# A change to a kernel

A Trainium2 kernel in raw Bass. Each change is traced through the code before it is run; then its result is given, and at the end why.

## The inputs

From the reference program:

~~~python
kernel_name = 'mk_adj_ffn_d1_adj_r2_9a0968'
~~~

The reference program's inputs, by name, type and shape:

~~~text
x: float32 [512, 128]
adj: int32 [512, 512]
L0_gnn_h_neigh: float32 [512, 128]
L0_gnn_Wq: float32 [128, 128]
L0_gnn_bq: float32 [128]
L0_gnn_Wk: float32 [128, 128]
L0_gnn_bk: float32 [128]
L0_gnn_Wv: float32 [128, 128]
L0_gnn_bv: float32 [128]
L0_gnn_Wo: float32 [128, 128]
L0_gnn_bo: float32 [128]
L0_gnn_E: float32 [2, 128]
L0_ffn_w1s: float32 [255, 128]
L0_ffn_b1s: float32 [255]
L0_ffn_w2s: float32 [255, 128, 128]
L0_ffn_b2s: float32 [255, 128]
~~~

## The kernel

This version passes the check below.

~~~python
from contextlib import ExitStack
import concourse.bass as bass
from concourse import mybir
F32 = mybir.dt.float32
I32 = mybir.dt.int32
F16 = mybir.dt.float16
BF16 = mybir.dt.bfloat16
AX_X = mybir.AxisListType.X
ALU = mybir.AluOpType
ACT = mybir.ActivationFunctionType
P = 128
N_TOK = 512
N_NEIGH = 512
D = 128
HEADS = 8
DH = D // HEADS
TILES = N_TOK // P
NT = N_NEIGH // P
UNITS = TILES * HEADS
DEPTH = 7
LEVELS = DEPTH + 1
NODES = 2 ** LEVELS - 1
NODES_PAD = 2 ** LEVELS
LEAVES = 2 ** DEPTH
LEAF0 = LEAVES - 1
EPS = 1e-5
MASKED = 1e9
SCALE = float(DH) ** -0.5
RING = 4
W2_PARTS = 4
HALF = 4
STEP = 2 * HALF
BY_DVE = (2, 3)
BY_ACT = STEP - sum(BY_DVE)
SUMS = STEP
SUMMED_AFTER = ((), (0, 1), (2,), (3,))
STORED_AFTER = ((), (), (0, 1), (2, 3))
LAG = 2
PARTS = 3
PAIRS = ((0, 0), (0, 1), (0, 2), (1, 0), (1, 1), (2, 0))
STACK = len(PAIRS) * DH
K_RUNS = ((0, 3, 0), (3, 2, 0), (5, 1, 0))
Q_SLICES = ((0, P), (P, N_TOK))
GROUPS = ((0, 2), (2, 4))
TILE_SLICES = tuple((lo // P, hi // P) for lo, hi in Q_SLICES)
Q_RUNS = tuple((r, 1, pair[0]) for r, pair in enumerate(PAIRS))
BIASES = 2 * D + NODES
BV, BO, B1 = 0, D, 2 * D
def list_entries(nc, engine, nodes, at):
    at = nc.s_assert_within(at, 0, TILES * NODES_PAD - STEP,
                            skip_runtime_bounds_check_because="at is a multiple of STEP inside the lists")
    _, found = nc.values_load_multi_w_load_instructions(
        nodes[0:1, bass.ds(at, STEP)], engines=(engine,), min_val=0, max_val=NODES,
        skip_runtime_bounds_check_because="entries are node numbers, NODES past the list's end")
    return found
def list_lengths(nc, engine, entries):
    _, lengths = nc.values_load_multi_w_load_instructions(
        entries[0:1, 0:TILES], engines=(engine,), min_val=STEP, max_val=NODES_PAD)
    return lengths
def tile_turns(nc, eng, lengths, nodes, turn, after):
    start = STEP
    for s in range(TILES):
        end = eng.snap(lengths[s] + start)
        with eng.Fori(start, end, STEP) as e:
            turn(s, list_entries(nc, eng.engine, nodes, e - start + s * NODES_PAD), e)
        after(s, end)
        start = end
def gnn_ffn_kernel(nc, x, adj, neigh_t, w_t, cols, rows, w1_t, w2_t, b2, k_parts, q_parts, x1_rows, out):
    with ExitStack() as ctx:
        def sb(name, shape, dt=F32):
            return ctx.enter_context(nc.sbuf_tensor(name, shape, dt))
        def ps(name):
            return ctx.enter_context(nc.psum_tensor(name, [P, 512], F32))
        def sem(name):
            return ctx.enter_context(nc.semaphore(name))
        def view(tensor, lo, size, dt, pattern, **dims):
            return tensor.rearrange("p a n -> p (a n)").bitcast(dt)[:, lo:lo + size].rearrange(pattern, **dims)
        w2 = sb("w2", [P, NODES_PAD, D])
        x_sb = sb("x_sb", [P, TILES, D])
        mask = sb("mask", [P, TILES, N_NEIGH], BF16)
        msg = sb("msg", [P, N_NEIGH])
        w_sb = sb("w_sb", [P, 4, D])
        col_sb = sb("col_sb", [P, 4])
        row_sb = sb("row_sb", [P, BIASES])
        w1_sb = sb("w1_sb", [P, NODES])
        b2_sb = sb("b2_sb", [P, 2, D])
        ident = sb("ident", [P, P])
        ones_h = sb("ones_h", [P, P], F16)
        before = sb("before", [P, P], F16)
        count_row = sb("count_row", [P, N_TOK], F16)
        tile_row = sb("tile_row", [P, TILES + 1])
        node_col = sb("node_col", [P, 2], F16)
        token_col = sb("token_col", [P, TILES], F16)
        mhalf = sb("mhalf", [P, TILES])
        stats = sb("stats", [P, TILES, 6])
        mv = sb("mv", [P, TILES, 2])
        veps = sb("veps", [P, TILES])
        rstd = sb("rstd", [P, TILES])
        row_pair = sb("row_pair", [P, 2, TILES * D])
        h_sb, o_sb = (row_pair[:, i, :].rearrange("p (t d) -> p t d", d=D) for i in range(2))
        h_t = sb("h_t", [P, N_TOK])
        early = sb("early", [P, 2 * HEADS + PARTS, N_NEIGH], BF16)
        k_st = early[:, 0:HEADS, :]
        q_st = early[:, HEADS:2 * HEADS, :]
        k_p = early[:, 2 * HEADS:, :]
        q_p = sb("q_p", [P, PARTS, N_TOK], BF16)
        v_st = sb("v_st", [P, NT, HEADS, PARTS, DH], BF16)
        prob = sb("prob", [P, RING, N_NEIGH])
        prob_t = sb("prob_t", [P, 2, 2, N_NEIGH], F16)
        negmax = sb("negmax", [P, TILES, HEADS])
        psums = sb("psums", [P, TILES, HEADS])
        live = sb("live", [P, TILES, HEADS])
        o_t = sb("o_t", [P, N_TOK])
        x1 = sb("x1", [P, TILES, D])
        sides = sb("sides", [P, TILES, LEAVES, 2], F16)
        path = sb("path", [P, TILES, NODES_PAD], F16)
        path_s = sb("path_s", [P, TILES, NODES_PAD], F16)
        picked = sb("picked", [P, TILES, LEVELS])
        picked_p = sb("picked_p", [P, TILES, PARTS, LEVELS], BF16)
        weight_s = sb("weight_s", [P, TILES, LEVELS])
        leaf_count = sb("leaf_count", [P, P], F16)
        pos = sb("pos", [P, TILES])
        from_tile = sb("from_tile", [P, TILES, TILES + 1], F16)
        coef = sb("coef", [P, TILES, NODES_PAD])
        turned_up = sb("turned_up", [1, TILES], I32)
        scaled_sb = sb("scaled_sb", [P, BY_ACT, D])
        active_h = sb("active_h", [P, 2, TILES], F16)
        active = sb("active", [P, 2 * TILES])
        rank = sb("rank", [P, 2 * TILES])
        counts_sb = sb("counts_sb", [P, 2, TILES + 1])
        entries = sb("entries", [1, TILES], I32)
        token_s = sb("token_s", [P, TILES], I32)
        adj_sb = prob[:].bitcast(I32)
        k_f, q_f, v_f = o_t[:], x1[:].rearrange("p t d -> p (t d)"), o_sb[:].rearrange("p t d -> p (t d)")
        perm = view(prob[:], 0, TILES * N_TOK, F16, "p (t s) -> p t s", s=N_TOK)
        chosen = view(prob[:], TILES * N_TOK, 2 * TILES * NODES_PAD, F16, "p (c k) -> p c k", c=2)
        nodes = view(row_pair[0:1], 0, TILES * NODES_PAD, I32, "p (a n) -> p (a n)", a=1)
        scores_b = view(mask[:], 0, TILES * NODES_PAD, F32, "p (t n) -> p t n", n=NODES_PAD)
        prod = prob_t[:].rearrange("p a b n -> p (a b n)").bitcast(F32).rearrange("p (t n) -> p t n", n=NODES_PAD)
        coef_t = prod.rearrange("p t n -> p (t n)").rearrange("p (c n) -> p c n", c=2)
        h_p = view(q_p[:], 0, TILES * 2 * D, F16, "p (t i d) -> p t i d", i=2, d=D)
        place_l = o_t[:].rearrange("p (t n) -> p t n", n=LEAVES)
        hs_t = msg
        acc = view(early[:], 0, (SUMS + 1) * TILES * D, F32, "p (j t d) -> p j t d", t=TILES, d=D)
        result = x1
        s_ps = ctx.enter_context(nc.psum_tensor("s_ps", [P, 4, 512], F32))
        score_ps = [s_ps[:, i, :] for i in range(2)]
        o_ps = [s_ps[:, 2 + i, 0:HEADS * PARTS * DH] for i in range(2)]
        turn_ps = [ps(f"turn_ps{i}") for i in range(2)]
        aux_ps = ps("aux_ps")
        misc_ps = ps("misc_ps")
        product_ps = [[s_ps[:, j, 0:D] for j in range(HALF)],
                      [b[:, 0:D] for b in (turn_ps[0], turn_ps[1], aux_ps, misc_ps)]]
        x_in, adj_in, w_in, neigh_in = sem("x_in"), sem("adj_in"), sem("w_in"), sem("neigh_in")
        col_in, row_in, b2_zero, b2_in, w1_in = (
            sem("col_in"), sem("row_in"), sem("b2_zero"), sem("b2_in"), sem("w1_in"))
        w2_in = [sem(f"w2_in{i}") for i in range(W2_PARTS)]
        consts, consts2, msg_ready, mask_ready = sem("consts"), sem("consts2"), sem("msg_ready"), sem("mask_ready")
        veps_ready, rstd_ready, h_ready, ht_ready = (
            sem("veps_ready"), sem("rstd_ready"), sem("h_ready"), sem("ht_ready"))
        x_biased, k_split, v_split = sem("x_biased"), sem("k_split"), sem("v_split")
        q_split, q_done, q_stacked = ([sem(f"{what}{i}") for i in range(len(Q_SLICES))]
                                      for what in ("q_split", "q_done", "q_stacked"))
        k_done, h_turned, v_done = sem("k_done"), sem("h_turned"), sem("v_done")
        k_out, q_out, k_stacked = sem("k_out"), sem("q_out"), sem("k_stacked")
        scored, masked, exped, turned, hi_moved, lo_moved, summed = (
            sem("scored"), sem("masked"), sem("exped"), sem("turned"), sem("hi_moved"), sem("lo_moved"),
            sem("summed"))
        o_moved = sem("o_moved")
        vstep = sem("vstep")
        live_ready, o_ready, o_turned, ot_ready, projected, x1_ready = (
            sem("live_ready"), sem("o_ready"), sem("o_turned"), sem("ot_ready"), sem("projected"), sem("x1_ready"))
        h_split, x1_out, node_scored, path_ready, leaves_counted, leaf_count_ready = (
            sem("h_split"), sem("x1_out"), sem("node_scored"), sem("path_ready"), sem("leaves_counted"),
            sem("leaf_count_ready"))
        placed, perm_ready, path_sorted, path_s_ready, h_sorted, hs_ready = (
            sem("placed"), sem("perm_ready"), sem("path_sorted"), sem("path_s_ready"), sem("h_sorted"),
            sem("hs_ready"))
        pos_ready, counts_moved, tokens_moved = sem("pos_ready"), sem("counts_moved"), sem("tokens_moved")
        tokens_sorted, counted, active_ready, ranked, chosen_ready, listed, lists_ready = (
            sem("tokens_sorted"), sem("counted"), sem("active_ready"), sem("ranked"), sem("chosen_ready"),
            sem("listed"), sem("lists_ready"))
        picked_ready, weighted, picked_split, weight_sorted, coef_ready, coef_turned, coef_t_ready = (
            sem("picked_ready"), sem("weighted"), sem("picked_split"), sem("weight_sorted"), sem("coef_ready"),
            sem("coef_turned"), sem("coef_t_ready"))
        x1_sorted, biased, bias_moved, acc_zero = (
            sem("x1_sorted"), sem("biased"), sem("bias_moved"), sem("acc_zero"))
        multiplied, multiplied_last, added, scaled, pooled = (
            [sem(f"{what}{half}") for half in range(2)]
            for what in ("multiplied", "multiplied_last", "added", "scaled", "pooled"))
        tile_done, stored = sem("tile_done"), sem("stored")
        block = ctx.enter_context(nc.Block())
        def stack(eng, dst, src, runs, stacked, lo=0, hi=512):
            parts = src.rearrange("i (c h) n -> (i c) h n", h=HEADS)
            for r, n, i in runs:
                eng.dma_start(dst[r * DH:(r + n) * DH, :, lo:hi], parts[i * DH:(i + n) * DH, :, lo:hi]).then_inc(stacked, 16)
        def by_act(half):
            first = (HALF - BY_DVE[0]) * half
            return [(first + j - BY_DVE[half], j) for j in range(BY_DVE[half], HALF)]
        @block.sync
        def _(sp):
            sp.dma_start(msg[:], neigh_t).then_inc(neigh_in, 16)
            sp.dma_start(x_sb[:], x.rearrange("(t p) d -> p t d", p=P)).then_inc(x_in, 16)
            sp.dma_start(adj_sb, adj.rearrange("(t p) n -> p t n", p=P)).then_inc(adj_in, 16)
            sp.wait_ge(k_split, 2 * PARTS)
            sp.dma_start(k_parts.rearrange("i p n -> p i n"), k_p[:]).then_inc(k_out, 16)
            for i, (lo, hi) in enumerate(Q_SLICES):
                sp.wait_ge(q_split[i], 2 * PARTS)
                sp.dma_start(q_parts.rearrange("i p n -> p i n")[:, :, lo:hi], q_p[:, :, lo:hi]).then_inc(q_out, 16)
                if i == 0:
                    sp.wait_ge(k_out, 16)
                    stack(sp, k_st, k_parts, K_RUNS, k_stacked)
                sp.wait_ge(q_out, 16 * (i + 1))
                stack(sp, q_st, q_parts, Q_RUNS, q_stacked[i], lo, hi)
            sp.wait_ge(k_stacked, 16 * len(K_RUNS))
            sp.wait_ge(b2_zero, 1)
            sp.dma_start(b2_sb[:, 0, :], b2[0:P, :]).then_inc(b2_in, 16)
            sp.dma_start(b2_sb[0:NODES - P, 1, :], b2[P:NODES, :]).then_inc(b2_in, 16)
            per = NODES_PAD // W2_PARTS
            for i in range(W2_PARTS):
                n0, n1 = i * per, min((i + 1) * per, NODES)
                sp.dma_start(w2[:, n0:n1, :], w2_t[:, n0 * D:n1 * D].rearrange("p (n o) -> p n o", o=D)
                             ).then_inc(w2_in[i], 16)
        @block.gpsimd
        def _(pool):
            nc.gpsimd.memset(ident[:], 0.0).then_inc(consts, 1)
            nc.gpsimd.memset(mhalf[:], -0.5).then_inc(consts, 1)
            pool.wait_ge(consts, 1)
            nc.gpsimd.affine_select(out=ident[:], in_=ident[:], compare_op=ALU.not_equal, fill=1.0,
                                    base=0, pattern=[[-1, P]], channel_multiplier=1).then_inc(consts, 1)
            nc.gpsimd.memset(b2_sb[:], 0.0).then_inc(b2_zero, 1)
            pool.wait_ge(consts, 3)
            for i, (t0, t1) in enumerate(TILE_SLICES):
                pool.wait_ge(veps_ready, i + 1)
                nc.gpsimd.tensor_tensor(rstd[:, t0:t1], veps[:, t0:t1], mhalf[:, t0:t1], ALU.pow
                                        ).then_inc(rstd_ready, 1)
            pool.wait_ge(row_in, 16)
            pool.wait_ge(h_ready, 2)
            nc.gpsimd.tensor_tensor(x_sb[:], x_sb[:], row_sb[:, BO:BO + D].unsqueeze(1).to_broadcast([P, TILES, D]),
                                    ALU.add).then_inc(x_biased, 1)
            for i in range(PARTS - 1):
                pool.wait_ge(v_split, 2 * i + 2)
                nc.gpsimd.tensor_tensor(v_f.rearrange("p (a c) -> p a c", c=DH),
                                        v_f.rearrange("p (a c) -> p a c", c=DH),
                                        v_st[:, :, :, i, :].rearrange("p m h c -> p (m h) c"),
                                        ALU.subtract).then_inc(v_split, 1)
            nc.gpsimd.memset(ones_h[:], 1.0).then_inc(consts2, 1)
            nc.gpsimd.memset(w2[:, NODES:NODES_PAD, :], 0.0).then_inc(consts2, 1)
            nc.gpsimd.memset(path[:], 0.0).then_inc(consts2, 1)
            nc.gpsimd.memset(before[:], 1.0).then_inc(consts2, 1)
            pool.wait_ge(consts2, 4)
            nc.gpsimd.memset(path[:, :, 0:1], 1.0).then_inc(consts2, 1)
            nc.gpsimd.affine_select(out=before[:], in_=before[:], compare_op=ALU.is_gt, fill=0.0,
                                    base=0, pattern=[[1, P]], channel_multiplier=-1).then_inc(consts2, 1)
            nc.gpsimd.iota(count_row[:], [[1, N_TOK]], base=0, channel_multiplier=0,
                           allow_small_or_imprecise_dtypes=True).then_inc(consts2, 1)
            nc.gpsimd.iota(tile_row[:], [[P, TILES + 1]], base=0, channel_multiplier=0,
                           allow_small_or_imprecise_dtypes=True).then_inc(consts2, 1)
            nc.gpsimd.iota(node_col[:], [[P, 2]], base=-NODES, channel_multiplier=1,
                           allow_small_or_imprecise_dtypes=True).then_inc(consts2, 1)
            nc.gpsimd.iota(token_col[:], [[P, TILES]], base=0, channel_multiplier=1,
                           allow_small_or_imprecise_dtypes=True).then_inc(consts2, 1)
            for i, (t0, t1) in enumerate(GROUPS):
                pool.wait_ge(veps_ready, 3 + i)
                nc.gpsimd.tensor_tensor(rstd[:, t0:t1], veps[:, t0:t1], mhalf[:, t0:t1], ALU.pow
                                        ).then_inc(rstd_ready, 1)
            pool.wait_ge(summed, UNITS)
            pool.wait_ge(lo_moved, UNITS)
            for i in range(len(Q_SLICES)):
                pool.wait_ge(q_stacked[i], 16 * len(Q_RUNS))
            pool.wait_ge(k_out, 16)
            nc.gpsimd.memset(acc[:, 1:SUMS], 0.0).then_inc(acc_zero, 1)
            for half in range(2):
                pool.sem_inc(pooled[half], STEP)
            pool.wait_ge(x1_out, 16)
            pool.wait_ge(tokens_moved, 1)
            for t in range(TILES):
                nc.gpsimd.indirect_dma_start(out=acc[:, 0, t, :], out_offset=None, in_=x1_rows,
                                             in_offset=bass.IndirectOffsetOnAxis(ap=token_s[:, t:t + 1], axis=0)
                                             ).then_inc(x1_sorted, 16)
            pool.wait_ge(lists_ready, 2)
            pool.wait_ge(acc_zero, 1)
            def pool_up(s, found, e):
                for half in range(2):
                    pool.wait_ge(scaled[half], e + STEP)
                    pool.wait_ge(pooled[half], e)
                    for i, j in by_act(half):
                        mine = acc[:, half * HALF + j, s, :]
                        ins = nc.gpsimd.tensor_tensor(mine, mine, scaled_sb[:, i, :], ALU.add)
                    ins.then_inc(pooled[half], STEP)
            def store(s, end):
                for tile in STORED_AFTER[s]:
                    pool.wait_ge(tile_done, tile + 1)
                    nc.gpsimd.indirect_dma_start(out=out, out_offset=bass.IndirectOffsetOnAxis(
                        ap=token_s[:, tile:tile + 1], axis=0), in_=result[:, tile, :], in_offset=None
                                                 ).then_inc(stored, 16)
            tile_turns(nc, pool, list_lengths(nc, pool.engine, entries), nodes, pool_up, store)
            pool.wait_ge(stored, 16 * TILES)
        @block.scalar
        def _(act):
            act.dma_start(col_sb[:], cols).then_inc(col_in, 16)
            act.dma_start(w_sb[:], w_t.rearrange("p (m o) -> p m o", m=4)).then_inc(w_in, 16)
            act.preload_act_table(ACT.Exp)
            act.dma_start(row_sb[:], rows.to_broadcast([P, BIASES])).then_inc(row_in, 16)
            act.dma_start(w1_sb[:], w1_t).then_inc(w1_in, 16)
            act.wait_ge(k_done, 1)
            nc.scalar.activation(k_f, aux_ps[:], ACT.Identity, bias=col_sb[:, 1:2]).then_inc(k_split, 1)
            for i in range(PARTS):
                act.wait_ge(k_split, 2 * i + 1)
                nc.scalar.activation(k_p[:, i, :], k_f, ACT.Copy).then_inc(k_split, 1)
            for i in range(PARTS):
                act.wait_ge(v_split, 2 * i + 1)
                nc.scalar.activation(v_st[:, :, :, i, :].rearrange("p m h c -> p (m h) c"),
                                     v_f.rearrange("p (a c) -> p a c", c=DH), ACT.Copy).then_inc(v_split, 1)
            for u in range(UNITS + LAG):
                if u >= LAG:
                    v = u - LAG
                    act.wait_ge(turned, v + 1)
                    if v >= 2:
                        act.wait_ge(summed, v - 1)
                    nc.scalar.activation(prob_t[:, v % 2, 0, :], turn_ps[v % 2][:], ACT.Copy).then_inc(hi_moved, 1)
                if u < UNITS:
                    t, h = divmod(u, HEADS)
                    act.wait_ge(masked, u + 1)
                    nc.scalar.activation(prob[:, u % RING, :], prob[:, u % RING, :], ACT.Exp,
                                         bias=negmax[:, t, h:h + 1], scale=-1.0,
                                         accum_out=psums[:, t, h:h + 1]).then_inc(exped, 1)
            act.preload_act_table(ACT.Gelu)
            for i, (t0, t1) in enumerate(GROUPS):
                act.wait_ge(o_turned, i + 1)
                nc.scalar.activation(o_t[:, t0 * P:t1 * P], turn_ps[i][:, t0 * P:t1 * P], ACT.Copy
                                     ).then_inc(ot_ready, 1)
            act.wait_ge(x1_ready, len(GROUPS))
            act.dma_start(x1_rows.rearrange("(t p) d -> p t d", p=P), x1[:]).then_inc(x1_out, 16)
            for i, (t0, t1) in enumerate(GROUPS):
                act.wait_ge(h_turned, 3 + i)
                nc.scalar.activation(h_t[:, t0 * P:t1 * P], turn_ps[i][:, t0 * P:t1 * P], ACT.Copy
                                     ).then_inc(ht_ready, 1)
            act.wait_ge(picked_ready, 1)
            nc.scalar.activation(picked[:], picked[:], ACT.Abs).then_inc(weighted, 1)
            act.wait_ge(weighted, 1)
            nc.scalar.activation(picked[:], picked[:], ACT.Gelu).then_inc(weighted, 1)
            act.wait_ge(path_sorted, 1)
            nc.scalar.activation(path_s[:], s_ps[:, 2:4, :].rearrange("p b (s n) -> p (b s) n", n=NODES_PAD),
                                 ACT.Copy).then_inc(path_s_ready, 1)
            act.wait_ge(listed, 1)
            nc.scalar.activation(nodes[:], s_ps[0:1, 0:2, :].rearrange("p a n -> p (a n)"), ACT.Copy,
                                 bias=float(NODES)).then_inc(lists_ready, 1)
            act.wait_ge(h_sorted, 1)
            nc.scalar.activation(hs_t[:], turn_ps[1][:], ACT.Copy).then_inc(hs_ready, 1)
            act.wait_ge(lists_ready, 2)
            lengths = list_lengths(nc, act.engine, entries)
            for c in range(2):
                act.wait_ge(coef_turned, c + 1)
                nc.scalar.activation(coef_t[:, c, :], (turn_ps[1], misc_ps)[c][:], ACT.Copy
                                     ).then_inc(coef_t_ready, 1)
            for half in range(2):
                act.sem_inc(scaled[half], STEP)
            def scale(s, found, e):
                for half in range(2):
                    act.wait_ge(multiplied_last[half], e)
                    act.wait_ge(pooled[half], e)
                    for i, j in by_act(half):
                        ins = nc.scalar.activation(scaled_sb[:, i, :], product_ps[half][j], ACT.Copy,
                                                   scale=coef[:, s, bass.ds(found[HALF * half + j], 1)])
                    ins.then_inc(scaled[half], STEP)
            def move_biases(s, end):
                if s < len(GROUPS):
                    t0, t1 = GROUPS[s]
                    act.wait_ge(biased, s + 1)
                    nc.scalar.activation(acc[:, SUMS, t0:t1], misc_ps[:, t0 * D:t1 * D].rearrange(
                        "p (t d) -> p t d", d=D), ACT.Copy).then_inc(bias_moved, 1)
            tile_turns(nc, act, lengths, nodes, scale, move_biases)
        @block.tensor
        def _(pe):
            def transposes(bank, src, done, t0=0, t1=TILES):
                for t in range(t0, t1):
                    last = nc.tensor.transpose(bank[:, t * P:(t + 1) * P], src[:, t, :], ident[:])
                last.then_inc(done, 1)
            pe.wait_ge(consts, 3)
            pe.wait_ge(w_in, 16)
            pe.wait_ge(msg_ready, 1)
            nc.tensor.matmul(aux_ps[:], w_sb[:, 1, :], msg[:], start=True, stop=True).then_inc(k_done, 1)
            for i, ((lo, hi), (t0, t1)) in enumerate(zip(Q_SLICES, TILE_SLICES)):
                pe.wait_ge(h_ready, i + 1)
                transposes(turn_ps[i], h_sb, h_turned, t0, t1)
                if i == 1:
                    for m in range(NT):
                        last = nc.tensor.matmul(turn_ps[0][:, m * D:(m + 1) * D], msg[:, m * P:(m + 1) * P],
                                                w_sb[:, 2, :], start=True, stop=True)
                    last.then_inc(v_done, 1)
                    pe.wait_ge(k_split, 1)
                pe.wait_ge(ht_ready, i + 1)
                nc.tensor.matmul((misc_ps, aux_ps)[i][:, 0:hi - lo], w_sb[:, 0, :], h_t[:, lo:hi],
                                 start=True, stop=True).then_inc(q_done[i], 1)
            def scores(u):
                t, h = divmod(u, HEADS)
                if u >= 2:
                    pe.wait_ge(masked, u - 1)
                if u == HEADS:
                    pe.wait_ge(q_stacked[1], 16 * len(Q_RUNS))
                nc.tensor.matmul(score_ps[u % 2], q_st[0:STACK, h, t * P:(t + 1) * P], k_st[0:STACK, h, :],
                                 start=True, stop=True).then_inc(scored, 1)
            def weighted_values(u):
                t, h = divmod(u, HEADS)
                pe.wait_ge(lo_moved, u + 1)
                if h == 0 and t >= 2:
                    pe.wait_ge(o_moved, t - 1)
                for i in range(2):
                    for m in range(NT):
                        last = nc.tensor.matmul(o_ps[t % 2][:, h * PARTS * DH:(h + 1) * PARTS * DH],
                                                prob_t[:, u % 2, i, m * P:(m + 1) * P],
                                                v_st[:, m, h].rearrange("p i c -> p (i c)"),
                                                start=(i == 0 and m == 0), stop=(i == 1 and m == NT - 1))
                last.then_inc(summed, 1)
            pe.wait_ge(k_stacked, 16 * len(K_RUNS))
            pe.wait_ge(q_stacked[0], 16 * len(Q_RUNS))
            scores(0)
            scores(1)
            for u in range(UNITS):
                if u + 2 < UNITS:
                    scores(u + 2)
                pe.wait_ge(exped, u + 1)
                if u >= 2:
                    pe.wait_ge(lo_moved, u - 1)
                if u == 0:
                    pe.wait_ge(v_split, 1)
                if u == 1:
                    pe.wait_ge(ht_ready, 2)
                for m in range(NT):
                    last = nc.tensor.transpose(turn_ps[u % 2][:, m * P:(m + 1) * P],
                                               prob[:, u % RING, m * P:(m + 1) * P], ident[:])
                last.then_inc(turned, 1)
                if u == LAG:
                    pe.wait_ge(v_split, 2 * PARTS)
                if u >= LAG:
                    weighted_values(u - LAG)
            for u in range(UNITS - LAG, UNITS):
                weighted_values(u)
            for i, (t0, t1) in enumerate(GROUPS):
                pe.wait_ge(o_ready, i + 1)
                transposes(turn_ps[i], o_sb, o_turned, t0, t1)
            for i, (t0, t1) in enumerate(GROUPS):
                pe.wait_ge(ot_ready, i + 1)
                for t in range(t0, t1):
                    last = nc.tensor.matmul((misc_ps, aux_ps)[i][:, t * D:(t + 1) * D], o_t[:, t * P:(t + 1) * P],
                                            w_sb[:, 3, :], start=True, stop=True)
                last.then_inc(projected, 1)
            for i, (t0, t1) in enumerate(GROUPS):
                pe.wait_ge(h_ready, 3 + i)
                transposes(turn_ps[i], h_sb, h_turned, t0, t1)
            pe.wait_ge(w1_in, 16)
            for i, (t0, t1) in enumerate(GROUPS):
                pe.wait_ge(ht_ready, 3 + i)
                for t in range(t0, t1):
                    last = nc.tensor.matmul(s_ps[:, i, (t - t0) * NODES_PAD:(t - t0) * NODES_PAD + NODES],
                                            h_t[:, t * P:(t + 1) * P], w1_sb[:], start=True, stop=True)
                last.then_inc(node_scored, 1)
            pe.wait_ge(consts2, 10)
            pe.wait_ge(path_ready, 1)
            for t in range(TILES):
                last = nc.tensor.matmul(aux_ps[:, 0:1], path[:, t, LEAF0:NODES], ones_h[:, 0:1],
                                        start=(t == 0), stop=(t == TILES - 1))
            last.then_inc(leaves_counted, 1)
            pe.wait_ge(leaf_count_ready, 1)
            for t in range(TILES):
                dst = turn_ps[0][:, t * LEAVES:(t + 1) * LEAVES]
                nc.tensor.matmul(dst, leaf_count[:], before[:], start=True, stop=False)
                for other in range(t):
                    nc.tensor.matmul(dst, ones_h[:], path[:, other, LEAF0:NODES], start=False, stop=False)
                last = nc.tensor.matmul(dst, before[:], path[:, t, LEAF0:NODES], start=False, stop=True)
            last.then_inc(placed, 1)
            def by_order(dst, s, values, stop=True):
                n = len(values(0))
                for t in range(TILES):
                    for i, value in enumerate(values(t)):
                        last = nc.tensor.matmul(dst, perm[:, t, s * P:(s + 1) * P], value,
                                                start=(t == 0 and i == 0), stop=(t == TILES - 1 and i == n - 1))
                return last
            pe.wait_ge(pos_ready, 1)
            for c in range(2):
                for t in range(TILES):
                    last = nc.tensor.matmul(aux_ps[:, c * (TILES + 1):(c + 1) * (TILES + 1)],
                                            path[:, t, c * P:(c + 1) * P], from_tile[:, t, :],
                                            start=(t == 0), stop=(t == TILES - 1))
            last.then_inc(counted, 1)
            pe.wait_ge(active_ready, 1)
            nc.tensor.matmul(misc_ps[:, 0:TILES], before[:], active_h[:, 0, :], start=True, stop=True)
            nc.tensor.matmul(misc_ps[:, TILES:2 * TILES], ones_h[:], active_h[:, 0, :], start=True, stop=False)
            nc.tensor.matmul(misc_ps[:, TILES:2 * TILES], before[:], active_h[:, 1, :], start=False, stop=True)
            for c in range(2):
                last = nc.tensor.matmul(misc_ps[0:1, 2 * TILES:3 * TILES], ones_h[:, 0:1], active_h[:, c, :],
                                        start=(c == 0), stop=(c == 1))
            last.then_inc(ranked, 1)
            pe.wait_ge(perm_ready, 1)
            for s in range(TILES):
                last = by_order(turn_ps[0][:, s:s + 1], s, lambda t: [token_col[:, t:t + 1]])
            last.then_inc(tokens_sorted, 1)
            for s in range(TILES):
                last = by_order(s_ps[:, 2 + s // 2, (s % 2) * NODES_PAD:(s % 2 + 1) * NODES_PAD], s,
                                lambda t: [path[:, t, :]])
            last.then_inc(path_sorted, 1)
            pe.wait_ge(chosen_ready, 1)
            for half in range(2):
                for c in range(2):
                    last = nc.tensor.matmul(s_ps[0:1, half, :], node_col[:, c:c + 1],
                                            chosen[:, c, half * 512:(half + 1) * 512],
                                            start=(c == 0), stop=(c == 1))
            last.then_inc(listed, 1)
            pe.wait_ge(picked_split, 2 * PARTS - 1)
            pe.wait_ge(counts_moved, 1)
            for s in range(TILES):
                last = by_order(aux_ps[:, s * PARTS * LEVELS:(s + 1) * PARTS * LEVELS], s,
                                lambda t: [picked_p[:, t].rearrange("p i l -> p (i l)")])
            last.then_inc(weight_sorted, 1)
            pe.wait_ge(h_split, 2)
            for t in range(TILES):
                for i in range(2):
                    last = nc.tensor.matmul(turn_ps[1][:], h_p[:, t, i, :], perm[:, t, :],
                                            start=(t == 0 and i == 0), stop=(t == TILES - 1 and i == 1))
            last.then_inc(h_sorted, 1)
            for i in range(W2_PARTS):
                pe.wait_ge(w2_in[i], 16)
            pe.wait_ge(b2_in, 32)
            pe.wait_ge(lists_ready, 2)
            lengths = list_lengths(nc, pe.engine, entries)
            pe.wait_ge(tokens_moved, 1)
            pe.wait_ge(hs_ready, 1)
            pe.wait_ge(coef_ready, 1)
            for c in range(2):
                transposes((turn_ps[1], misc_ps)[c], coef[:, :, c * P:(c + 1) * P], coef_turned)
            def products(s, found, e):
                for half in range(2):
                    pe.wait_ge(added[half], e)
                    if (s, half) == (0, 1):
                        pe.wait_ge(coef_t_ready, 2)
                    if half == 1 and 1 <= s <= len(GROUPS):
                        pe.wait_ge(bias_moved, s)
                    for j in range(HALF):
                        if j == BY_DVE[half]:
                            ins.then_inc(multiplied[half], STEP)
                            pe.wait_ge(scaled[half], e)
                        ins = nc.tensor.matmul(product_ps[half][j], hs_t[:, s * P:(s + 1) * P],
                                               w2[:, bass.ds(found[HALF * half + j], 1), :
                                                  ].rearrange("p n o -> p (n o)"), start=True, stop=True)
                    ins.then_inc(multiplied_last[half], STEP)
            def biases(s, end):
                if s < len(GROUPS):
                    pe.wait_ge(scaled[1], end)
                    for tile in range(*GROUPS[s]):
                        for c in range(2):
                            last = nc.tensor.matmul(misc_ps[:, tile * D:(tile + 1) * D],
                                                    coef_t[:, c, tile * P:(tile + 1) * P], b2_sb[:, c, :],
                                                    start=(c == 0), stop=(c == 1))
                    last.then_inc(biased, 1)
            tile_turns(nc, pe, lengths, nodes, products, biases)
        @block.vector
        def _(dve):
            steps = [0]
            def then(ins):
                steps[0] += 1
                ins.then_inc(vstep, 1)
                dve.wait_ge(vstep, steps[0])
            def statistics(src, t0=0, t1=TILES):
                for t in range(t0, t1):
                    ins = nc.vector.bn_stats(stats[:, t, :], src[:, t, :])
                then(ins)
                for t in range(t0, t1):
                    ins = nc.vector.bn_aggr(mv[:, t, :], stats[:, t, :])
                then(ins)
                nc.vector.tensor_scalar(veps[:, t0:t1], mv[:, t0:t1, 1], EPS, None, ALU.add).then_inc(veps_ready, 1)
            def normalise(src, nth, t0=0, t1=TILES):
                dve.wait_ge(rstd_ready, nth)
                for t in range(t0, t1):
                    ins = nc.vector.tensor_scalar(h_sb[:, t, :], src[:, t, :], mv[:, t, 0:1],
                                                  rstd[:, t:t + 1], ALU.subtract, ALU.mult)
                ins.then_inc(h_ready, 1)
            def split(src, parts, done, at=0):
                for i in range(len(parts)):
                    nc.vector.tensor_copy(parts[i], src).then_inc(done, 1)
                    at += 1
                    if i < len(parts) - 1:
                        dve.wait_ge(done, at)
                        nc.vector.tensor_tensor(src, src, parts[i], ALU.subtract).then_inc(done, 1)
                        at += 1
                        dve.wait_ge(done, at)
            for half in range(2):
                dve.sem_inc(added[half], STEP)
            dve.wait_ge(neigh_in, 16)
            dve.wait_ge(col_in, 16)
            nc.vector.tensor_scalar(msg[:], msg[:], col_sb[:, 3:4], None, ALU.add).then_inc(msg_ready, 1)
            dve.wait_ge(x_in, 16)
            for t0, t1 in TILE_SLICES:
                statistics(x_sb, t0, t1)
            def turn_back(i):
                lo, hi = Q_SLICES[i]
                dve.wait_ge(h_turned, i + 1)
                nc.vector.tensor_copy(h_t[:, lo:hi], turn_ps[i][:, lo:hi]).then_inc(ht_ready, 1)
            def key_rest(i):
                dve.wait_ge(k_split, 2 * i + 2)
                nc.vector.tensor_tensor(k_f, k_f, k_p[:, i, :], ALU.subtract).then_inc(k_split, 1)
            def query_parts(i):
                lo, hi = Q_SLICES[i]
                dve.wait_ge(q_done[i], 1)
                nc.vector.tensor_scalar(q_f[:, lo:hi], (misc_ps, aux_ps)[i][:, 0:hi - lo], col_sb[:, 0:1], -SCALE,
                                        ALU.add, ALU.mult).then_inc(q_split[i], 1)
                dve.wait_ge(q_split[i], 1)
                split(q_f[:, lo:hi], [q_p[:, j, lo:hi] for j in range(PARTS)], q_split[i], 1)
            normalise(x_sb, 1, *TILE_SLICES[0])
            key_rest(0)
            turn_back(0)
            normalise(x_sb, 2, *TILE_SLICES[1])
            key_rest(1)
            query_parts(0)
            turn_back(1)
            dve.wait_ge(v_done, 1)
            dve.wait_ge(row_in, 16)
            nc.vector.tensor_tensor(v_f.rearrange("p (m d) -> p m d", d=D),
                                    turn_ps[0][:].rearrange("p (m d) -> p m d", d=D),
                                    row_sb[:, BV:BV + D].unsqueeze(1).to_broadcast([P, NT, D]), ALU.add
                                    ).then_inc(v_split, 1)
            query_parts(1)
            dve.wait_ge(adj_in, 16)
            nc.vector.tensor_scalar(mask[:], adj_sb, 0.0, MASKED, ALU.is_equal, ALU.mult).then_inc(mask_ready, 1)
            dve.wait_ge(mask_ready, 1)
            for u in range(UNITS + LAG):
                if u < UNITS:
                    t, h = divmod(u, HEADS)
                    dve.wait_ge(scored, u + 1)
                    if u >= RING:
                        dve.wait_ge(turned, u - RING + 1)
                    nc.vector.tensor_tensor_reduce(out=prob[:, u % RING, :], in0=score_ps[u % 2],
                                                   in1=mask[:, t, :], scale=1.0, scalar=3.0e38,
                                                   op0=ALU.add, op1=ALU.min,
                                                   accum_out=negmax[:, t, h:h + 1]).then_inc(masked, 1)
                if u >= LAG:
                    v = u - LAG
                    dve.wait_ge(hi_moved, v + 1)
                    nc.vector.tensor_tensor(prob_t[:, v % 2, 1, :], turn_ps[v % 2][:], prob_t[:, v % 2, 0, :],
                                            ALU.subtract).then_inc(lo_moved, 1)
                if u >= HEADS + LAG + 1 and (u - LAG - 1) % HEADS == 0 or u == UNITS + LAG - 1:
                    t = (u - LAG - 1) // HEADS - 1 if u < UNITS + LAG - 1 else TILES - 1
                    dve.wait_ge(summed, HEADS * (t + 1))
                    nc.vector.tensor_reduce(o_sb[:, t, :].rearrange("p (h c) -> p h c", c=DH),
                                            o_ps[t % 2].rearrange("p (h i c) -> p h c i", i=PARTS, c=DH),
                                            AX_X, ALU.add).then_inc(o_moved, 1)
            dve.wait_ge(exped, UNITS)
            dve.wait_ge(masked, UNITS)
            nc.vector.reciprocal(psums[:], psums[:]).then_inc(live_ready, 1)
            nc.vector.tensor_scalar(live[:], negmax[:], 0.5 * MASKED, None, ALU.is_lt).then_inc(live_ready, 1)
            dve.wait_ge(live_ready, 2)
            then(nc.vector.tensor_tensor(live[:], live[:], psums[:], ALU.mult))
            dve.wait_ge(o_moved, TILES)
            by_head = o_sb[:].rearrange("p t (h c) -> p (t h) c", c=DH)
            scale = live[:].rearrange("p t h -> p (t h)").unsqueeze(2)
            for t0, t1 in GROUPS:
                part = by_head[:, t0 * HEADS:t1 * HEADS, :]
                nc.vector.tensor_tensor(part, part, scale[:, t0 * HEADS:t1 * HEADS, :].to_broadcast(
                    [P, (t1 - t0) * HEADS, DH]), ALU.mult).then_inc(o_ready, 1)
            dve.wait_ge(x_biased, 1)
            for i, (t0, t1) in enumerate(GROUPS):
                dve.wait_ge(projected, i + 1)
                nc.vector.tensor_tensor(x1[:, t0:t1], x_sb[:, t0:t1], (misc_ps, aux_ps)[i][:, t0 * D:t1 * D
                                        ].rearrange("p (t d) -> p t d", d=D), ALU.add).then_inc(x1_ready, 1)
                dve.wait_ge(x1_ready, i + 1)
                statistics(x1, t0, t1)
            for i, (t0, t1) in enumerate(GROUPS):
                normalise(x1, 3 + i, t0, t1)
            dve.wait_ge(h_ready, 4)
            nc.vector.tensor_copy(h_p[:, :, 0, :], h_sb[:]).then_inc(h_split, 1)
            dve.wait_ge(h_split, 1)
            nc.vector.tensor_tensor(h_p[:, :, 1, :], h_sb[:], h_p[:, :, 0, :], ALU.subtract).then_inc(h_split, 1)
            node_scores = s_ps[:, 0:2, :].rearrange("p b (t n) -> p (b t) n", n=NODES_PAD)
            b1 = row_sb[:, B1:].unsqueeze(1)
            dve.wait_ge(consts2, 10)
            for i, (t0, t1) in enumerate(GROUPS):
                dve.wait_ge(node_scored, i + 1)
                then(nc.vector.tensor_tensor(scores_b[:, t0:t1, 0:LEAF0], node_scores[:, t0:t1, 0:LEAF0],
                                             b1[:, :, 0:LEAF0].to_broadcast([P, t1 - t0, LEAF0]), ALU.add))
                nc.vector.tensor_scalar(sides[:, t0:t1, 0:LEAF0, 0], scores_b[:, t0:t1, 0:LEAF0], 0.0, None,
                                        ALU.is_le)
                ins = nc.vector.tensor_scalar(sides[:, t0:t1, 0:LEAF0, 1], scores_b[:, t0:t1, 0:LEAF0], 0.0, None,
                                              ALU.is_gt)
            then(ins)
            for l in range(DEPTH):
                n, at = 2 ** l, 2 ** l - 1
                child = path[:, :, 2 * at + 1:2 * at + 1 + 2 * n].rearrange("p t (n c) -> p t n c", c=2)
                ins = nc.vector.tensor_tensor(child, sides[:, :, at:at + n, :], path[:, :, at:at + n].unsqueeze(3
                                              ).to_broadcast([P, TILES, n, 2]), ALU.mult)
                if l < DEPTH - 1:
                    then(ins)
            ins.then_inc(path_ready, 1)
            dve.wait_ge(leaves_counted, 1)
            nc.vector.tensor_copy(leaf_count[:], aux_ps[:, 0:1].to_broadcast([P, P])).then_inc(leaf_count_ready, 1)
            then(nc.vector.tensor_tensor(scores_b[:, :, LEAF0:NODES], node_scores[:, :, LEAF0:NODES],
                                         b1[:, :, LEAF0:NODES].to_broadcast([P, TILES, LEAVES]), ALU.add))
            dve.wait_ge(path_ready, 1)
            then(nc.vector.tensor_tensor(prod[:, :, 0:NODES], scores_b[:, :, 0:NODES], path[:, :, 0:NODES],
                                         ALU.mult))
            dve.wait_ge(placed, 1)
            then(nc.vector.tensor_tensor(place_l, turn_ps[0][:].rearrange("p (t n) -> p t n", n=LEAVES),
                                         path[:, :, LEAF0:NODES], ALU.mult))
            then(nc.vector.tensor_reduce(pos[:], place_l, AX_X, ALU.add))
            nc.vector.tensor_tensor(from_tile[:], pos[:].unsqueeze(2).to_broadcast([P, TILES, TILES + 1]),
                                    tile_row[:].unsqueeze(1).to_broadcast([P, TILES, TILES + 1]), ALU.is_ge
                                    ).then_inc(pos_ready, 1)
            for t in range(TILES):
                ins = nc.vector.tensor_scalar(perm[:, t, :], count_row[:], pos[:, t:t + 1], None, ALU.is_equal)
            ins.then_inc(perm_ready, 1)
            dve.wait_ge(counted, 1)
            counts = aux_ps[:, 0:2 * (TILES + 1)].rearrange("p (c t) -> p c t", c=2)
            nc.vector.tensor_copy(counts_sb[:], counts).then_inc(counts_moved, 1)
            dve.wait_ge(counts_moved, 1)
            nc.vector.tensor_tensor(active_h[:], counts_sb[:, :, 0:TILES], counts_sb[:, :, 1:], ALU.is_gt
                                    ).then_inc(active_ready, 1)
            then(nc.vector.tensor_tensor(active[:].rearrange("p (c t) -> p c t", c=2), counts_sb[:, :, 0:TILES],
                                         counts_sb[:, :, 1:], ALU.is_gt))
            for l in range(LEVELS):
                ins = nc.vector.tensor_reduce(picked[:, :, l], prod[:, :, 2 ** l - 1:2 ** (l + 1) - 1], AX_X, ALU.add)
            ins.then_inc(picked_ready, 1)
            dve.wait_ge(tokens_sorted, 1)
            nc.vector.tensor_copy(token_s[:], turn_ps[0][:, 0:TILES]).then_inc(tokens_moved, 1)
            dve.wait_ge(ranked, 1)
            then(nc.vector.tensor_copy(rank[:], misc_ps[:, 0:2 * TILES]))
            for c in range(2):
                for s in range(TILES):
                    i = c * TILES + s
                    ins = nc.vector.tensor_scalar(chosen[:, c, s * NODES_PAD:(s + 1) * NODES_PAD],
                                                  count_row[:, 0:NODES_PAD], rank[:, i:i + 1],
                                                  active[:, i:i + 1], ALU.is_equal, ALU.mult)
            ins.then_inc(chosen_ready, 1)
            length = misc_ps[0:1, 2 * TILES:3 * TILES]
            then(nc.vector.tensor_scalar(turned_up[:], length, STEP - 1.0, None, ALU.add))
            nc.vector.tensor_scalar(entries[:], turned_up[:], -STEP, None, ALU.bitwise_and).then_inc(lists_ready, 1)
            dve.wait_ge(weighted, 2)
            split(picked[:], [picked_p[:, :, i, :] for i in range(PARTS)], picked_split)
            dve.wait_ge(weight_sorted, 1)
            parts = aux_ps[:, 0:TILES * PARTS * LEVELS].rearrange("p (s i l) -> p s l i", i=PARTS, l=LEVELS)
            then(nc.vector.tensor_reduce(weight_s[:], parts, AX_X, ALU.add))
            dve.wait_ge(path_s_ready, 1)
            for l in range(LEVELS):
                n = 2 ** l
                nc.vector.tensor_tensor(coef[:, :, n - 1:2 * n - 1], path_s[:, :, n - 1:2 * n - 1],
                                        weight_s[:, :, l:l + 1].to_broadcast([P, TILES, n]), ALU.mult)
            nc.vector.memset(coef[:, :, NODES:NODES_PAD], 0.0).then_inc(coef_ready, 1)
            dve.wait_ge(x1_sorted, 16 * TILES)
            dve.wait_ge(acc_zero, 1)
            dve.wait_ge(lists_ready, 2)
            lengths = list_lengths(nc, dve.engine, entries)
            def add_up(s, found, e):
                for half in range(2):
                    dve.wait_ge(multiplied[half], e)
                    dve.wait_ge(added[half], e)
                    for j in range(BY_DVE[half]):
                        mine = acc[:, half * HALF + j, s, :]
                        ins = nc.vector.scalar_tensor_tensor(
                            out=mine, in0=product_ps[half][j], scalar=coef[:, s, bass.ds(found[HALF * half + j], 1)],
                            in1=mine, op0=ALU.mult, op1=ALU.add)
                    ins.then_inc(added[half], STEP)
            def sum_up(s, end):
                if not SUMMED_AFTER[s]:
                    return
                for half in range(2):
                    dve.wait_ge(added[half], end)
                    dve.wait_ge(pooled[half], end)
                dve.wait_ge(bias_moved, min(s, len(GROUPS)))
                for tile in SUMMED_AFTER[s]:
                    nc.vector.tensor_reduce(result[:, tile, :], acc[:, :, tile, :].rearrange("p j d -> p d j"),
                                            AX_X, ALU.add).then_inc(tile_done, 1)
            tile_turns(nc, dve, lengths, nodes, add_up, sum_up)
_INS = ("x", "adj", "neigh_t", "w_t", "cols", "rows", "w1_t", "w2_t", "b2")
def kernel(**inputs):
    import numpy as np
    import concourse.bacc as bacc
    from concourse.bass_utils import run_bass_kernel_spmd as run
    g = {k: np.asarray(v) for k, v in inputs.items()}
    by_channel = np.arange(D).reshape(HEADS, DH).T.reshape(-1)
    wq, wk = g["L0_gnn_Wq"][by_channel], g["L0_gnn_Wk"][by_channel]
    bq, bk = g["L0_gnn_bq"][by_channel], g["L0_gnn_bk"][by_channel]
    laid = {
        "x": g["x"],
        "adj": g["adj"],
        "neigh_t": g["L0_gnn_h_neigh"].T,
        "w_t": np.concatenate([wq.T, wk.T, g["L0_gnn_Wv"].T, g["L0_gnn_Wo"].T], axis=1),
        "cols": np.stack([bq, bk, g["L0_gnn_E"][0], g["L0_gnn_E"][1]], axis=1),
        "rows": np.concatenate([g["L0_gnn_bv"], g["L0_gnn_bo"], g["L0_ffn_b1s"]])[None],
        "w1_t": g["L0_ffn_w1s"].T,
        "w2_t": g["L0_ffn_w2s"].transpose(1, 0, 2).reshape(D, NODES * D),
        "b2": g["L0_ffn_b2s"],
    }
    nc = bacc.Bacc("TRN2", target_bir_lowering=False, num_devices=1)
    arrays, args = {}, []
    for name in _INS:
        a = np.ascontiguousarray(laid[name])
        arrays[f"in_{name}"] = a
        args.append(nc.dram_tensor(f"in_{name}", a.shape, mybir.dt.from_np(a.dtype), kind="ExternalInput").ap())
    for name in ("k_parts", "q_parts"):
        args.append(nc.dram_tensor(name, (PARTS, D, 512), BF16, kind="Internal").ap())
    args.append(nc.dram_tensor("x1_rows", (N_TOK, D), F32, kind="Internal").ap())
    args.append(nc.dram_tensor("out_x", (N_TOK, D), F32, kind="ExternalOutput").ap())
    gnn_ffn_kernel(nc, *args)
    result = run(nc, [arrays], core_ids=[0])
    return result.results[0]["out_x"]
~~~

## The check

Each version is built for the chip and then run in the instruction-level simulator with its race detector on. The run must end, and the outputs must be finite and agree with the reference within bounds. A version can fail by a data race, a semaphore race, a deadlock, NaN or inf, wrong values, a read of memory that it has not written, or a refusal by the build. The simulator fills memory that was never written with NaN and refuses most reads of bytes that still belong to an earlier tile.

## Change 1, to the kernel above

~~~diff
--- before.py
+++ after.py
@@ -159,10 +159,10 @@
         veps_ready, rstd_ready, h_ready, ht_ready = (
             sem("veps_ready"), sem("rstd_ready"), sem("h_ready"), sem("ht_ready"))
         x_biased, k_split, v_split = sem("x_biased"), sem("k_split"), sem("v_split")
-        q_split, q_done, q_stacked = ([sem(f"{what}{i}") for i in range(len(Q_SLICES))]
-                                      for what in ("q_split", "q_done", "q_stacked"))
+        q_split, q_done, q_out, q_stacked = (
+            [sem(f"{what}{i}") for i in range(len(Q_SLICES))] for what in ("q_split", "q_done", "q_out", "q_stacked"))
         k_done, h_turned, v_done = sem("k_done"), sem("h_turned"), sem("v_done")
-        k_out, q_out, k_stacked = sem("k_out"), sem("q_out"), sem("k_stacked")
+        k_out, k_stacked = sem("k_out"), sem("k_stacked")
         scored, masked, exped, turned, hi_moved, lo_moved, summed = (
             sem("scored"), sem("masked"), sem("exped"), sem("turned"), sem("hi_moved"), sem("lo_moved"),
             sem("summed"))
@@ -193,7 +193,8 @@
         def stack(eng, dst, src, runs, stacked, lo=0, hi=512):
             parts = src.rearrange("i (c h) n -> (i c) h n", h=HEADS)
             for r, n, i in runs:
-                eng.dma_start(dst[r * DH:(r + n) * DH, :, lo:hi], parts[i * DH:(i + n) * DH, :, lo:hi]).then_inc(stacked, 16)
+                eng.dma_start(dst[r * DH:(r + n) * DH, :, lo:hi],
+                              parts[i * DH:(i + n) * DH, :, lo:hi]).then_inc(stacked, 16)
         def by_act(half):
             first = (HALF - BY_DVE[0]) * half
             return [(first + j - BY_DVE[half], j) for j in range(BY_DVE[half], HALF)]
@@ -206,12 +207,12 @@
             sp.dma_start(k_parts.rearrange("i p n -> p i n"), k_p[:]).then_inc(k_out, 16)
             for i, (lo, hi) in enumerate(Q_SLICES):
                 sp.wait_ge(q_split[i], 2 * PARTS)
-                sp.dma_start(q_parts.rearrange("i p n -> p i n")[:, :, lo:hi], q_p[:, :, lo:hi]).then_inc(q_out, 16)
+                sp.dma_start(q_parts.rearrange("i p n -> p i n")[:, :, lo:hi], q_p[:, :, lo:hi]).then_inc(q_out[i], 16)
                 if i == 0:
                     sp.wait_ge(k_out, 16)
                     stack(sp, k_st, k_parts, K_RUNS, k_stacked)
-                sp.wait_ge(q_out, 16 * (i + 1))
-                stack(sp, q_st, q_parts, Q_RUNS, q_stacked[i], lo, hi)
+            sp.wait_ge(q_out[1], 16)
+            stack(sp, q_st, q_parts, Q_RUNS, q_stacked[1], *Q_SLICES[1])
             sp.wait_ge(k_stacked, 16 * len(K_RUNS))
             sp.wait_ge(b2_zero, 1)
             sp.dma_start(b2_sb[:, 0, :], b2[0:P, :]).then_inc(b2_in, 16)
@@ -312,6 +313,9 @@
                 act.wait_ge(v_split, 2 * i + 1)
                 nc.scalar.activation(v_st[:, :, :, i, :].rearrange("p m h c -> p (m h) c"),
                                      v_f.rearrange("p (a c) -> p a c", c=DH), ACT.Copy).then_inc(v_split, 1)
+                if i == 1:
+                    act.wait_ge(q_out[0], 16)
+                    stack(act, q_st, q_parts, Q_RUNS, q_stacked[0], *Q_SLICES[0])
             for u in range(UNITS + LAG):
                 if u >= LAG:
                     v = u - LAG
~~~

### Trace

1. The diff, hunk by hunk.
 - Semaphores: the single `q_out` becomes a list `q_out[0]`, `q_out[1]`; `k_out` and `k_stacked` stay.
 - `stack`: a line break only.
 - SP block: the write of q slice i now increments `q_out[i]`; the wait and the slice 0 stack leave the loop; slice 1 is stacked after the loop behind `q_out[1] >= 16`.
 - ACT block: after the v_st activation with i == 1, a wait on `q_out[0] >= 16` and six stacking DMAs from `q_parts` columns 0:128 into `q_st` columns 0:128, incrementing `q_stacked[0]`.

2. Names and semaphore budget. Is any use of the old scalar `q_out` left? Its printed uses are the SP increment and the SP wait, both rewritten; Pool waits on `k_out` and `q_stacked`, never on `q_out`. The comprehension yields four lists for four names in matching order. The semaphore count rises by one, to about a hundred, and the Trainium skill's overview gives 256 per core.

3. SP program by hand.
 - `k_split >= 6`, then the k_parts write (`k_out` 16).
 - i = 0: `q_split[0] >= 6`, the q_parts[:, :, 0:128] write (`q_out[0]` 16), `k_out >= 16`, three K stacks (`k_stacked` 48).
 - i = 1: `q_split[1] >= 6`, the q_parts[:, :, 128:512] write (`q_out[1]` 16).
 - After the loop: `q_out[1] >= 16`, six stacks (`q_stacked[1]` 96), then `k_stacked >= 48` and the b2 and w2 loads.
 The value 6 in `q_split[i]`: one from the `tensor_scalar` with `-SCALE`, five from `split` (three copies, two subtractions). All three parts are complete when SP reads `q_p`.

4. Does each stack read only landed DRAM bytes? Slice 0 reads columns 0:128 of all rows of parts 0, 1 and 2; the DMA counted by `q_out[0]` writes all 128 rows of three parts in those columns. The increment is the full 16, and only one DMA feeds that semaphore, so no other transfer can fill the count. The DMA page of the Trainium skill says the data has landed once the full 16 has arrived, and that this also orders a dependent DMA issued afterwards. ACT itself waits before issuing, so crossing from the SP queue to the ACT queue needs nothing more. Slice 1 has the same form with `q_out[1]`.

5. Operands of the six ACT DMAs. `Q_RUNS` is (r, 1, i), so the destination is `q_st[r*16:(r+1)*16, :, 0:128]`, shape [16, 8, 128] BF16. The source is rows i*16 to i*16+16 of `(i c)`, 8 heads, 128 columns: the same shape and dtype. Rows covered are 0 to 96, equal to STACK. An ACT DMA is a plain HWDGE copy without a cast, which that queue permits. Each DMA has 128 short runs, far below the descriptor limit.

6. Do concurrent transfers overlap? The ACT stacks write `q_st` columns 0:128 and read DRAM columns 0:128. SP may at that time write DRAM columns 128:512 and `q_st` columns 128:512. These byte sets are disjoint. The K stacks write `early` slots 0 to 7 and `q_st` is slots 8 to 15; the k_parts write reads slots 16 to 18. Within the six ACT DMAs the destination rows differ, and repeated sources are only reads. Queue order is not needed anywhere here.

7. Does the new ACT wait close a cycle? At i == 1 ACT has passed `v_split >= 3`.
 - `v_split` 1 comes from DVE after `query_parts(0)`, so `q_split[0]`'s instructions have already been issued by then; 2 from ACT, 3 from Pool.
 - `q_out[0]` needs SP past `k_split >= 6`. Those increments come from ACT's bias activation (1), three ACT copies (2, 4, 6) and DVE `key_rest` (3, 5). ACT finishes issuing its k copies before the v loop.
 - SP issues the slice 0 write before waiting for the K stack or slice 1.
 Nothing in this chain needs an ACT instruction after the new wait, so it is met.

8. Others waiting on ACT during that stall. Pool's i = 1 subtraction waits `v_split >= 4`, incremented by the activation issued before the stall. DVE's `query_parts(1)` needs `q_done[1]`, which PE gives after `k_split >= 1` and `ht_ready >= 2`; both `ht_ready` increments at that stage are DVE's. PE then stops at `k_stacked >= 48` and `q_stacked[0] >= 96`; six times 16 is 96, now supplied by ACT. ACT then takes i = 2 at `v_split >= 5`, from Pool. The softmax loop's first ACT wait is `masked >= 1`, which follows PE's scores. No edge returns to the stall.

9. Is any `v_split` or `q_stacked` wait ambiguous? The `v_split` sequence 1 to 6 keeps its alternation between ACT and Pool; the DMA adds no increment there. `q_stacked[0]` has only ACT-issued increments and `q_stacked[1]` only SP-issued ones, and both are awaited at their total of 96.

10. Did removing SP's wait on slice 0 drop protection for reuse of `q_p`? DVE later writes `h_p` over `q_p`. The slice 0 read of `q_p` completes before ACT's `q_out[0]` wait passes, so before `q_stacked[0]` rises, before PE's scores, and before the `scored` counts DVE waits for. Slice 1 goes through `q_out[1]`, `q_stacked[1]`, PE at u == 8, and `scored`. The chain remains for both slices.

11. Reuse of `early` by `acc`. The Pool memset of `acc[:, 1:SUMS]` waits for `summed` 32, both `q_stacked` at 96 and `k_out` 16, so every ACT-issued stack has landed. `acc[:, 0]` lies over `early` slots 0 and 1 of k_st; its gather follows on Pool, after the PE reads through `summed`. `acc[:, SUMS]` lies at bytes 16384 to 18432, inside k_p; its ACT write comes after `biased`, far behind the `k_out` completion that SP awaited before stacking K. PE's first K read waits for 48.

12. First-read coverage. Scores for u = 0 to 7 read `q_st` columns 0:128 after `q_stacked[0]`; u = 8 first reads columns 128:256, behind `q_stacked[1] >= 96`. Rows read are 0:96, all written. No unwritten byte is reached.

13. Weighing. The riskiest new access is ACT's cross-queue read of `q_parts` columns 0:128, closed by `act.wait_ge(q_out[0], 16)` on a semaphore with a single producer. The possible stall is satisfied from instructions issued earlier, and arithmetic is untouched. The forecast is that this version builds, ends and matches the reference.

Verdict before the run: it passes the check (chance of passing: 96 in 100).

### Result

The version passed the check.

## Why change 1 passed

A near version failed with a semaphore race:

~~~text
SemaphoreRace: SP (I-64) increments semaphore 134:q_out from 16 to 32 and is not ordered after Activation (I-390)'s wait for it >= 16, which can be met by SP (I-58) (incremented it to 16) and also by this update: on hardware the wait may pass after either.
~~~

From that version to this one:

~~~diff
--- before.py
+++ after.py
@@ -160,8 +160,8 @@
             sem("veps_ready"), sem("rstd_ready"), sem("h_ready"), sem("ht_ready"))
         x_biased, k_split, v_split = sem("x_biased"), sem("k_split"), sem("v_split")
-        q_split, q_done, q_stacked = ([sem(f"{what}{i}") for i in range(len(Q_SLICES))]
-                                      for what in ("q_split", "q_done", "q_stacked"))
+        q_split, q_done, q_out, q_stacked = (
+            [sem(f"{what}{i}") for i in range(len(Q_SLICES))] for what in ("q_split", "q_done", "q_out", "q_stacked"))
         k_done, h_turned, v_done = sem("k_done"), sem("h_turned"), sem("v_done")
-        k_out, q_out, k_stacked = sem("k_out"), sem("q_out"), sem("k_stacked")
+        k_out, k_stacked = sem("k_out"), sem("k_stacked")
         scored, masked, exped, turned, hi_moved, lo_moved, summed = (
             sem("scored"), sem("masked"), sem("exped"), sem("turned"), sem("hi_moved"), sem("lo_moved"),
@@ -194,5 +194,6 @@
             parts = src.rearrange("i (c h) n -> (i c) h n", h=HEADS)
             for r, n, i in runs:
-                eng.dma_start(dst[r * DH:(r + n) * DH, :, lo:hi], parts[i * DH:(i + n) * DH, :, lo:hi]).then_inc(stacked, 16)
+                eng.dma_start(dst[r * DH:(r + n) * DH, :, lo:hi],
+                              parts[i * DH:(i + n) * DH, :, lo:hi]).then_inc(stacked, 16)
         def by_act(half):
             first = (HALF - BY_DVE[0]) * half
@@ -207,9 +208,9 @@
             for i, (lo, hi) in enumerate(Q_SLICES):
                 sp.wait_ge(q_split[i], 2 * PARTS)
-                sp.dma_start(q_parts.rearrange("i p n -> p i n")[:, :, lo:hi], q_p[:, :, lo:hi]).then_inc(q_out, 16)
+                sp.dma_start(q_parts.rearrange("i p n -> p i n")[:, :, lo:hi], q_p[:, :, lo:hi]).then_inc(q_out[i], 16)
                 if i == 0:
                     sp.wait_ge(k_out, 16)
                     stack(sp, k_st, k_parts, K_RUNS, k_stacked)
-            sp.wait_ge(q_out, 16 * len(Q_SLICES))
+            sp.wait_ge(q_out[1], 16)
             stack(sp, q_st, q_parts, Q_RUNS, q_stacked[1], *Q_SLICES[1])
             sp.wait_ge(k_stacked, 16 * len(K_RUNS))
@@ -314,5 +315,5 @@
                                      v_f.rearrange("p (a c) -> p a c", c=DH), ACT.Copy).then_inc(v_split, 1)
                 if i == 1:
-                    act.wait_ge(q_out, 16)
+                    act.wait_ge(q_out[0], 16)
                     stack(act, q_st, q_parts, Q_RUNS, q_stacked[0], *Q_SLICES[0])
             for u in range(UNITS + LAG):
~~~

ACT now stacks query slice 0 while SP goes on to write slice 1, and SP no longer waits for slice 0 in between. ACT's stack is safe only if its wait proves that the slice 0 write to `q_parts` has landed. `act.wait_ge(q_out[0], 16)` proves it, because one DMA alone feeds `q_out[0]`. SP's own `sp.wait_ge(q_out[1], 16)` does the same for slice 1.

The near version used a single `q_out` for both writes, with `act.wait_ge(q_out, 16)`. Its message names SP (I-58), which brought the count to 16, and SP (I-64), which took it to 32. These are the two slice writes from `.then_inc(q_out, 16)`. Nothing ordered the second after ACT's wait or after the first write's increment, so either could meet it.

The rule is the checker's. The Trainium skill's DMA page gives the chip's mechanism: a DMA's increment arrives in parts from engines that finish independently, so two DMAs in flight on one semaphore can fill a count of 16 before the first has landed. ACT could then read stale `q_parts` columns (not run on a chip).

In the starting kernel a shared `q_out` was safe because SP executed `sp.wait_ge(q_out, 16 * (i + 1))` at 16 before it issued the slice 1 write.

The trace in hindsight. The forecast was right. Step 4 decided it: "only one DMA feeds that semaphore, so no other transfer can fill the count", which is exactly what the near version lacked. Steps 7 and 8 rightly closed the stall: the slice 0 write needs `k_split` at 6 and `q_split[0]` at 6, and neither depends on an ACT instruction after the new wait. The clean run settles that doubt for the checker.

Step 9 is false in one detail: "The `v_split` sequence 1 to 6 keeps its alternation between ACT and Pool". Value 1 is DVE's; ACT gives 2, 4 and 6, Pool gives 3 and 5. Its conclusion stands, and step 7 had value 1 right. No step rested on left-out lines.

To carry over. When a DMA's consumer moves to another engine and the issuer's wait between two DMAs goes away, check whether both DMAs increment one semaphore. A wait for the first one's count then needs a semaphore that only that DMA feeds, unless the second increment is ordered after that wait or after the first DMA's increment.
